# A change to a kernel

A Trainium2 kernel in Tile for eight cores. Each change is traced through the code before it is run; then its result is given, and at the end why.

## The inputs

From the reference program:

~~~python
kernel_name = 'mk_seq_preln_d1_jaxref_r8_d4477a'
~~~

The reference program's inputs, by name, type and shape, before any split over the cores:

~~~text
L0_attn_x: bfloat16 [1, 2048, 256]
L0_attn_Wq: bfloat16 [256, 2048]
L0_attn_Wk: bfloat16 [256, 512]
L0_attn_Wv: bfloat16 [256, 512]
L0_attn_Wo: bfloat16 [2048, 256]
L0_attn_gq: bfloat16 [128]
L0_attn_gk: bfloat16 [128]
L0_ffn_gate_w: bfloat16 [704, 256]
L0_ffn_up_w: bfloat16 [704, 256]
L0_ffn_down_w: bfloat16 [256, 704]
L0_ffn_gate_s: bfloat16 [704]
L0_ffn_up_s: bfloat16 [704]
L0_ffn_down_s: bfloat16 [256]
~~~

## The kernel

This version passes the check below.

~~~python
import concourse.bass as bass
import concourse.tile as tile
from concourse import mybir
BF = mybir.dt.bfloat16
F32 = mybir.dt.float32
ACT = mybir.ActivationFunctionType
OP = mybir.AluOpType
GROUPS = [list(range(8))]
EPS_LN = 1e-5
EPS_RMS = 1e-6
NT = 16
PIECES = [[2, 3, 4, 5, 6, 7], [8, 9, 10, 11, 12, 13, 14, 15], [0, 1]]
CHUNKS = [1, 2, 3, 4, 5, 6, 7, 0]
def input_shard_spec():
    cores = ("core_a", "core_b", "hbm")
    return {
        "L0_attn_Wq": (None, cores),
        "L0_attn_Wk": (None, ("core_a", "core_b")),
        "L0_attn_Wv": (None, ("core_a", "core_b")),
    }
def kernel(tc, ins, outs):
    nc = tc.nc
    x = ins["L0_attn_x"]
    out = outs[0]
    from contextlib import ExitStack
    with ExitStack() as ctx:
        const = ctx.enter_context(tc.sbuf_pool(name="const", bufs=1))
        work = ctx.enter_context(tc.sbuf_pool(name="work", bufs=2))
        pwork = ctx.enter_context(tc.sbuf_pool(name="pwork", bufs=4))
        psS = ctx.enter_context(tc.psum_pool(name="psS", bufs=2))
        psO = ctx.enter_context(tc.psum_pool(name="psO", bufs=1))
        psM = ctx.enter_context(tc.psum_pool(name="psM", bufs=2))
        x_sb = const.tile([128, NT, 256], BF, name="x_sb")
        xv = x[0].rearrange("(t p) c -> p t c", p=128)
        nc.sync.dma_start(x_sb[:, 0:2, :], xv[:, 0:2, :])
        wqkv = const.tile([128, 2, 4, 128], BF, name="wqkv")
        nc.scalar.dma_start(wqkv[:, :, 0:2, :], ins["L0_attn_Wq"].rearrange("(c p) (h d) -> p c h d", p=128, d=128))
        nc.sync.dma_start(x_sb[:, 2:4, :], xv[:, 2:4, :])
        nc.scalar.dma_start(wqkv[:, :, 2, :], ins["L0_attn_Wk"].rearrange("(c p) d -> p c d", p=128))
        nc.scalar.dma_start(wqkv[:, :, 3, :], ins["L0_attn_Wv"].rearrange("(c p) d -> p c d", p=128))
        gvec = const.tile([128, 2], BF, name="gvec")
        nc.gpsimd.dma_start(gvec[:, 0:1], ins["L0_attn_gq"].rearrange("(p o) -> p o", o=1))
        nc.gpsimd.dma_start(gvec[:, 1:2], ins["L0_attn_gk"].rearrange("(p o) -> p o", o=1))
        for a, b in ((4, 8), (8, 12), (12, 16)):
            nc.sync.dma_start(x_sb[:, a:b, :], xv[:, a:b, :])
        sv = const.tile([128, 2, 6], BF, name="sv")
        nc.gpsimd.memset(sv[:], 0.0)
        graw = const.tile([128, 6, 256], BF, name="graw")
        uraw = const.tile([128, 6, 256], BF, name="uraw")
        draw = const.tile([128, 2, 768], BF, name="draw")
        dsv = const.tile([128, 2], BF, name="dsv")
        for w, dst, k in (("gate", graw, 0), ("up", uraw, 1)):
            nc.gpsimd.memset(dst[64:128, 5, :], 0.0)
            W = ins[f"L0_ffn_{w}_w"]
            nc.sync.dma_start(dst[:, 0:5, :], W[0:640, :].rearrange("(t p) c -> p t c", p=128))
            nc.sync.dma_start(dst[0:64, 5, :], W[640:704, :])
            s = ins[f"L0_ffn_{w}_s"]
            nc.gpsimd.dma_start(sv[:, k, 0:5], s[0:640].rearrange("(t p) -> p t", p=128))
            nc.gpsimd.dma_start(sv[0:64, k, 5:6], s[640:704].rearrange("(p o) -> p o", o=1))
        nc.gpsimd.memset(draw[:, :, 704:768], 0.0)
        nc.sync.dma_start(draw[:, :, 0:704], ins["L0_ffn_down_w"].rearrange("(c p) i -> p c i", p=128))
        nc.gpsimd.dma_start(dsv[:], ins["L0_ffn_down_s"].rearrange("(c p) -> p c", p=128))
        wo = const.tile([128, 16, 256], BF, name="wo")
        nc.sync.dma_start(wo[:], ins["L0_attn_Wo"].rearrange("(k p) c -> p k c", p=128))
        pid = nc.sync.partition_id()
        xown = []
        for i, tiles in enumerate(PIECES):
            xo = const.tile([16 * len(tiles), 256], BF, name=f"xown{i}")
            for k, t in enumerate(tiles):
                nc.sync.dma_start(xo[16 * k : 16 * k + 16, :], x[0, bass.ds(pid * 16 + t * 128, 16), :])
            xown.append(xo)
        ident = const.tile([128, 128], BF, name="ident")
        nc.gpsimd.memset(ident[:], 0.0)
        nc.gpsimd.affine_select(out=ident[:], in_=ident[:], compare_op=OP.not_equal, fill=1.0, base=0,
                                pattern=[[-1, 128]], channel_multiplier=1)
        mhalf = const.tile([128, 4], F32, name="mhalf")
        nc.gpsimd.memset(mhalf[:], -0.5)
        g2 = const.tile([128, 1], F32, name="g2")
        nc.vector.tensor_tensor(g2[:], gvec[:, 0:1], gvec[:, 1:2], OP.mult)
        qT = const.tile([128, 2, 2048], BF, name="qT")
        kT = const.tile([128, 2048], BF, name="kT")
        qkv = const.tile([128, NT, 4, 130], BF, name="qkv")
        nc.gpsimd.memset(qkv[:, :, 3, 128:129], 1.0)
        def prep(u):
            xc = work.tile([128, 2, 256], BF, name="xc")
            mv = work.tile([128, 2, 2], F32, name="mv")
            e1 = work.tile([128, 2], F32, name="e1")
            r4 = work.tile([128, 2, 4], F32, name="r4")
            ss = work.tile([128, 2, 4], F32, name="ss")
            for i in range(2):
                t = 2 * u + i
                st = work.tile([128, 6], F32, name="st", bufs=4)
                nc.vector.bn_stats(st[:], x_sb[:, t, :])
                nc.vector.bn_aggr(mv[:, i, :], st[:])
                nc.vector.tensor_scalar(xc[:, i, :], x_sb[:, t, :], mv[:, i, 0:1], None, OP.subtract)
            nc.vector.tensor_scalar(e1[:], mv[:, :, 1], EPS_LN, EPS_RMS, OP.add, OP.mult)
            nc.vector.tensor_scalar(ss[:, :, 3], mv[:, :, 1], EPS_LN, None, OP.add)
            xtp = psM.tile([128, 2, 256], BF, name="m")
            for c in range(2):
                for i in range(2):
                    nc.tensor.transpose(xtp[:, c, 128 * i : 128 * i + 128], xc[:, i, 128 * c : 128 * c + 128], ident[:])
            xT = work.tile([128, 2, 256], BF, name="xT")
            nc.vector.tensor_copy(xT[:], xtp[:])
            for i in range(2):
                t = 2 * u + i
                qp = psM.tile([128, 4, 128], F32, name="m")
                for c in range(2):
                    nc.tensor.matmul(qp[:], lhsT=xT[:, c, 128 * i : 128 * i + 128], rhs=wqkv[:, c], start=c == 0, stop=c == 1)
                for j in range(3):
                    junk = work.tile([128, 128], BF, name="junk")
                    nc.scalar.activation(junk[:], qp[:, j, :], ACT.Square, scale=128.0 ** -0.5, accum_out=ss[:, i, j : j + 1])
                nc.vector.tensor_scalar(ss[:, i, 0:3], ss[:, i, 0:3], e1[:, i : i + 1], None, OP.add)
                nc.gpsimd.tensor_tensor(r4[:, i, :], ss[:, i, :], mhalf[:], OP.pow)
                nc.vector.tensor_tensor(qkv[:, t, :, 0:128], qp[:], r4[:, i, :].unsqueeze(2).to_broadcast([128, 4, 128]), OP.mult)
            tp = psM.tile([128, 3, 256], BF, name="m")
            for j in range(3):
                for i in range(2):
                    nc.tensor.transpose(tp[:, j, 128 * i : 128 * i + 128], qkv[:, 2 * u + i, j, 0:128], ident[:])
            nc.vector.tensor_copy(qT[:, :, 256 * u : 256 * u + 256], tp[:, 0:2, :])
            nc.vector.tensor_scalar(kT[:, 256 * u : 256 * u + 256], tp[:, 2, :], g2[:], None, OP.mult)
        osb = [const.tile([128, len(t), 256], BF, name=f"osb{i}") for i, t in enumerate(PIECES)]
        where = {t: (i, k) for i, ts in enumerate(PIECES) for k, t in enumerate(ts)}
        def att(c):
            op = psO.tile([128, 2, 512], F32, name="o")
            q0 = 256 * c
            pend = []
            def pv(p, pt):
                for j in range(2):
                    kt = 2 * p + j
                    base = 512 * j
                    qts = [1] if (p == c and j == 1) else [0, 1]
                    for h in range(2):
                        for qt in qts:
                            if len(qts) == 1:
                                l = pt[:, base + 128 * h : base + 128 * h + 128]
                            else:
                                l = pt[:, base + 256 * h + 128 * qt : base + 256 * h + 128 * qt + 128]
                            last = 2 * c + qt
                            nc.tensor.matmul(op[:, qt, 129 * h : 129 * h + 129], lhsT=l, rhs=qkv[:, kt, 3, 0:129],
                                             start=kt == 0 and h == 0, stop=kt == last and h == 1, skip_group_check=True)
            for p in range(c + 1):
                s = psS.tile([128, 1024], F32, name="s")
                pt = pwork.tile([128, 1024], BF, name="pt")
                for j in range(2):
                    kt = 2 * p + j
                    lk = kT[:, 128 * kt : 128 * kt + 128]
                    if p == c and j == 1:
                        nc.tensor.matmul(s[:, 512:768].rearrange("p (h q) -> p h q", h=2), lhsT=lk,
                                         rhs=qT[:, :, q0 + 128 : q0 + 256], start=True, stop=True)
                    else:
                        nc.tensor.matmul(s[:, 512 * j : 512 * j + 512].rearrange("p (h q) -> p h q", h=2), lhsT=lk,
                                         rhs=qT[:, :, q0 : q0 + 256], start=True, stop=True)
                n = 768 if p == c else 1024
                nc.scalar.activation(pt[:, 0:n], s[:, 0:n], ACT.Exp, scale=128.0 ** -0.5)
                if p == c:
                    d0 = pt[:, 0:512].rearrange("p (h q) -> p h q", h=2)[:, :, 0:128]
                    d1 = pt[:, 512:768].rearrange("p (h q) -> p h q", h=2)
                    for d in (d0, d1):
                        nc.gpsimd.affine_select(out=d, in_=d, compare_op=OP.is_ge, fill=0.0, base=0,
                                                pattern=[[0, 2], [1, 128]], channel_multiplier=-1)
                pend.append((p, pt))
                if len(pend) > 1:
                    pv(*pend.pop(0))
            for e in pend:
                pv(*e)
            r = work.tile([128, 2, 2], F32, name="r")
            ov = op[:, :, 0:258].rearrange("p t (h e) -> p t h e", h=2)
            nc.vector.reciprocal(r[:], ov[:, :, :, 128])
            i, k = where[2 * c]
            dst = osb[i][:, k : k + 2, :].rearrange("p t (h d) -> p t h d", h=2)
            nc.vector.tensor_tensor(dst, ov[:, :, :, 0:128], r[:].unsqueeze(3).to_broadcast([128, 2, 2, 128]), OP.mult)
        rcv = [const.tile([16 * len(t), 8, 256], BF, name=f"rcv{i}") for i, t in enumerate(PIECES)]
        fin = [const.tile([128, len(t), 256], BF, name=f"fin{i}") for i, t in enumerate(PIECES)]
        def exchange(i):
            with tc.collective(replica_groups=GROUPS, shared_outs=[rcv[i][:]], sems=1) as cc:
                inc = cc.remote_dma_broadcast_einops(rcv[i][:], osb[i][:], remote_sem=cc.sems[0],
                                                     rearrange="R (S a) t c -> S (t a) R c")
                cc.wait_inc(cc.sems[0], inc, acquire=[rcv[i][:]])
        gT = const.tile([128, 2, 768], BF, name="gT")
        uT = const.tile([128, 2, 768], BF, name="uT")
        dT = const.tile([128, 6, 256], BF, name="dT")
        def weights():
            for k, (raw, T) in enumerate(((graw, gT), (uraw, uT))):
                for t in range(6):
                    nc.gpsimd.tensor_scalar(raw[:, t, :], raw[:, t, :], sv[:, k, t : t + 1], None, OP.mult)
                for c in range(2):
                    ps = psM.tile([128, 768], BF, name="m")
                    for t in range(6):
                        nc.tensor.transpose(ps[:, 128 * t : 128 * t + 128], raw[:, t, 128 * c : 128 * c + 128], ident[:])
                    nc.scalar.copy(T[:, c, :], ps[:])
            for c in range(2):
                nc.gpsimd.tensor_scalar(draw[:, c, :], draw[:, c, :], dsv[:, c : c + 1], None, OP.mult)
                ps = psM.tile([128, 768], BF, name="m")
                for t in range(6):
                    nc.tensor.transpose(ps[:, 128 * t : 128 * t + 128], draw[:, c, 128 * t : 128 * t + 128], ident[:])
                nc.vector.tensor_copy(dT[:, :, 128 * c : 128 * c + 128], ps[:].rearrange("p (t h) -> p t h", t=6))
        def post(i):
            n = 16 * len(PIECES[i])
            oT = work.tile([128, 16, n], BF, name=f"oT{i}", bufs=1)
            for half in range(2):
                ps = psM.tile([128, 8, n], BF, name="m")
                for k in range(8):
                    kk = 8 * half + k
                    nc.tensor.transpose(ps[:, k, :], rcv[i][:, kk // 2, 128 * (kk % 2) : 128 * (kk % 2) + 128], ident[0:n, 0:n])
                nc.vector.tensor_copy(oT[:, 8 * half : 8 * half + 8, :], ps[:])
            yp = psM.tile([n, 256], F32, name="m")
            for k in range(16):
                nc.tensor.matmul(yp[:], lhsT=oT[:, k, :], rhs=wo[:, k, :], start=k == 0, stop=k == 15)
            x2 = work.tile([n, 256], F32, name=f"x2{i}", bufs=1)
            nc.vector.tensor_tensor(x2[:], yp[:], xown[i][:], OP.add)
            st = work.tile([n, 6], F32, name="st2")
            m2 = work.tile([n, 2], F32, name="m2")
            r2 = work.tile([n, 1], F32, name="r2")
            nc.vector.bn_stats(st[:], x2[:])
            nc.vector.bn_aggr(m2[:], st[:])
            nc.vector.tensor_scalar(r2[:], m2[:, 1:2], EPS_LN, None, OP.add)
            nc.gpsimd.tensor_tensor(r2[:], r2[:], mhalf[0:n, 0:1], OP.pow)
            xn = work.tile([n, 256], BF, name=f"xn2{i}", bufs=1)
            nc.vector.tensor_scalar(xn[:], x2[:], m2[:, 0:1], r2[:], OP.subtract, OP.mult)
            ps = psM.tile([128, 2, n], BF, name="m")
            for c in range(2):
                nc.tensor.transpose(ps[:, c, :], xn[:, 128 * c : 128 * c + 128], ident[0:n, 0:n])
            xnT = work.tile([128, 2, n], BF, name=f"xnT{i}", bufs=1)
            nc.vector.tensor_copy(xnT[:], ps[:])
            hT = work.tile([128, 6, n], BF, name=f"hT{i}", bufs=1)
            for lo, hi in ((0, 3), (3, 6)):
                gp = psM.tile([128, 3, n], F32, name="m")
                up = psM.tile([128, 3, n], F32, name="m")
                for T, ps in ((gT, gp), (uT, up)):
                    for t in range(lo, hi):
                        for c in range(2):
                            nc.tensor.matmul(ps[:, t - lo, :], lhsT=T[:, c, 128 * t : 128 * t + 128], rhs=xnT[:, c, :],
                                             start=c == 0, stop=c == 1)
                th = work.tile([128, 3, n], F32, name=f"th{i}", bufs=2)
                nc.scalar.activation(th[:], gp[:], ACT.Tanh, scale=0.5)
                a = work.tile([128, 3, n], F32, name=f"a{i}", bufs=2)
                nc.vector.scalar_tensor_tensor(a[:], th[:], 1.0, gp[:], OP.add, OP.mult)
                nc.vector.scalar_tensor_tensor(hT[:, lo:hi, :], a[:], 0.5, up[:], OP.mult, OP.mult)
            dp = psM.tile([n, 256], F32, name="m")
            for t in range(6):
                nc.tensor.matmul(dp[:], lhsT=hT[:, t, :], rhs=dT[:, t, :], start=t == 0, stop=t == 5)
            y = work.tile([n, 256], BF, name=f"y{i}", bufs=1)
            nc.vector.tensor_tensor(y[:], dp[:], x2[:], OP.add)
            with tc.collective(replica_groups=GROUPS, shared_outs=[fin[i][:]], sems=1) as cc:
                inc = cc.remote_dma_broadcast_einops(fin[i][:], y[:], remote_sem=cc.sems[0],
                                                     repeat="R (t a) c -> S (R a) t c", sizes={"a": 16})
                cc.wait_inc(cc.sems[0], inc, acquire=[fin[i][:]])
            t0, t1 = PIECES[i][0], PIECES[i][-1] + 1
            nc.sync.dma_start(out[0].rearrange("(t p) c -> p t c", p=128)[:, t0:t1, :], fin[i][:])
        prep(0)
        done = 1
        for c in CHUNKS:
            while done <= c:
                prep(done)
                done += 1
            if c == 3:
                weights()
            att(c)
            if c == 3:
                exchange(0)
            if c == 6:
                post(0)
            if c == 7:
                exchange(1)
        exchange(2)
        post(1)
        post(2)
~~~

## The check

Each version is built for the chip and then run in the instruction-level simulator with its race detector on. The run must end, and the outputs must be finite and agree with the reference within bounds. A version can fail by a data race, a semaphore race, a deadlock, NaN or inf, wrong values, a read of memory that it has not written, or a refusal by the build. The simulator fills memory that was never written with NaN and refuses most reads of bytes that still belong to an earlier tile. Tile gives a tile its slot at its first write; tiles of one tag take their slots in the order in which the code first writes them, while other ready work may be reordered; a deadlock over slots is found when the kernel is built.

## Change 1, to the kernel above

~~~diff
--- before.py
+++ after.py
@@ -1,3 +1,4 @@
+from contextlib import ExitStack
 import concourse.bass as bass
 import concourse.tile as tile
 from concourse import mybir
@@ -5,11 +6,12 @@
 F32 = mybir.dt.float32
 ACT = mybir.ActivationFunctionType
 OP = mybir.AluOpType
+ET = mybir.EngineType
 GROUPS = [list(range(8))]
 EPS_LN = 1e-5
 EPS_RMS = 1e-6
 NT = 16
-PIECES = [[2, 3, 4, 5, 6, 7], [8, 9, 10, 11, 12, 13, 14, 15], [0, 1]]
+PIECES = [[2, 3, 4, 5, 6, 7], [8, 9, 10, 11, 12, 13], [14, 15, 0, 1]]
 CHUNKS = [1, 2, 3, 4, 5, 6, 7, 0]
 def input_shard_spec():
     cores = ("core_a", "core_b", "hbm")
@@ -22,14 +24,13 @@
     nc = tc.nc
     x = ins["L0_attn_x"]
     out = outs[0]
-    from contextlib import ExitStack
     with ExitStack() as ctx:
         const = ctx.enter_context(tc.sbuf_pool(name="const", bufs=1))
-        work = ctx.enter_context(tc.sbuf_pool(name="work", bufs=2))
-        pwork = ctx.enter_context(tc.sbuf_pool(name="pwork", bufs=4))
-        psS = ctx.enter_context(tc.psum_pool(name="psS", bufs=2))
+        work = ctx.enter_context(tc.sbuf_pool(name="work", bufs=3))
+        pwork = ctx.enter_context(tc.sbuf_pool(name="pwork", bufs=6))
+        psS = ctx.enter_context(tc.psum_pool(name="psS", bufs=3))
         psO = ctx.enter_context(tc.psum_pool(name="psO", bufs=1))
-        psM = ctx.enter_context(tc.psum_pool(name="psM", bufs=2))
+        psM = ctx.enter_context(tc.psum_pool(name="psM", bufs=3))
         x_sb = const.tile([128, NT, 256], BF, name="x_sb")
         xv = x[0].rearrange("(t p) c -> p t c", p=128)
         nc.sync.dma_start(x_sb[:, 0:2, :], xv[:, 0:2, :])
@@ -43,23 +44,22 @@
         nc.gpsimd.dma_start(gvec[:, 1:2], ins["L0_attn_gk"].rearrange("(p o) -> p o", o=1))
         for a, b in ((4, 8), (8, 12), (12, 16)):
             nc.sync.dma_start(x_sb[:, a:b, :], xv[:, a:b, :])
-        sv = const.tile([128, 2, 6], BF, name="sv")
-        nc.gpsimd.memset(sv[:], 0.0)
         graw = const.tile([128, 6, 256], BF, name="graw")
         uraw = const.tile([128, 6, 256], BF, name="uraw")
         draw = const.tile([128, 2, 768], BF, name="draw")
-        dsv = const.tile([128, 2], BF, name="dsv")
-        for w, dst, k in (("gate", graw, 0), ("up", uraw, 1)):
+        grow = const.tile([128, 768], BF, name="grow")
+        urow = const.tile([128, 768], BF, name="urow")
+        drow = const.tile([128, 256], BF, name="drow")
+        for w, dst, row in (("gate", graw, grow), ("up", uraw, urow)):
             nc.gpsimd.memset(dst[64:128, 5, :], 0.0)
+            nc.gpsimd.memset(row[:, 704:768], 0.0)
             W = ins[f"L0_ffn_{w}_w"]
             nc.sync.dma_start(dst[:, 0:5, :], W[0:640, :].rearrange("(t p) c -> p t c", p=128))
             nc.sync.dma_start(dst[0:64, 5, :], W[640:704, :])
-            s = ins[f"L0_ffn_{w}_s"]
-            nc.gpsimd.dma_start(sv[:, k, 0:5], s[0:640].rearrange("(t p) -> p t", p=128))
-            nc.gpsimd.dma_start(sv[0:64, k, 5:6], s[640:704].rearrange("(p o) -> p o", o=1))
+            nc.sync.dma_start(row[:, 0:704], ins[f"L0_ffn_{w}_s"][:].unsqueeze(0).to_broadcast([128, 704]))
         nc.gpsimd.memset(draw[:, :, 704:768], 0.0)
         nc.sync.dma_start(draw[:, :, 0:704], ins["L0_ffn_down_w"].rearrange("(c p) i -> p c i", p=128))
-        nc.gpsimd.dma_start(dsv[:], ins["L0_ffn_down_s"].rearrange("(c p) -> p c", p=128))
+        nc.sync.dma_start(drow[:], ins["L0_ffn_down_s"][:].unsqueeze(0).to_broadcast([128, 256]))
         wo = const.tile([128, 16, 256], BF, name="wo")
         nc.sync.dma_start(wo[:], ins["L0_attn_Wo"].rearrange("(k p) c -> p k c", p=128))
         pid = nc.sync.partition_id()
@@ -76,12 +76,13 @@
         mhalf = const.tile([128, 4], F32, name="mhalf")
         nc.gpsimd.memset(mhalf[:], -0.5)
         g2 = const.tile([128, 1], F32, name="g2")
-        nc.vector.tensor_tensor(g2[:], gvec[:, 0:1], gvec[:, 1:2], OP.mult)
-        qT = const.tile([128, 2, 2048], BF, name="qT")
-        kT = const.tile([128, 2048], BF, name="kT")
-        qkv = const.tile([128, NT, 4, 130], BF, name="qkv")
-        nc.gpsimd.memset(qkv[:, :, 3, 128:129], 1.0)
+        qT = [const.tile([128, 2, 256], BF, name=f"qT{u}") for u in range(8)]
+        kT = [const.tile([128, 256], BF, name=f"kT{u}") for u in range(8)]
+        qkv = [const.tile([128, 4, 130], BF, name=f"qkv{t}") for t in range(NT)]
+        for t in range(NT):
+            nc.gpsimd.memset(qkv[t][:, 3, 128:129], 1.0)
         def prep(u):
+            early = u < 3
             xc = work.tile([128, 2, 256], BF, name="xc")
             mv = work.tile([128, 2, 2], F32, name="mv")
             e1 = work.tile([128, 2], F32, name="e1")
@@ -95,15 +96,23 @@
                 nc.vector.tensor_scalar(xc[:, i, :], x_sb[:, t, :], mv[:, i, 0:1], None, OP.subtract)
             nc.vector.tensor_scalar(e1[:], mv[:, :, 1], EPS_LN, EPS_RMS, OP.add, OP.mult)
             nc.vector.tensor_scalar(ss[:, :, 3], mv[:, :, 1], EPS_LN, None, OP.add)
+            if u == 0:
+                nc.vector.tensor_tensor(g2[:], gvec[:, 0:1], gvec[:, 1:2], OP.mult)
+            yield
             xtp = psM.tile([128, 2, 256], BF, name="m")
-            for c in range(2):
-                for i in range(2):
+            for i in range(2):
+                for c in range(2):
                     nc.tensor.transpose(xtp[:, c, 128 * i : 128 * i + 128], xc[:, i, 128 * c : 128 * c + 128], ident[:])
             xT = work.tile([128, 2, 256], BF, name="xT")
-            nc.vector.tensor_copy(xT[:], xtp[:])
-            for i in range(2):
-                t = 2 * u + i
+            if early:
+                nc.scalar.copy(xT[:], xtp[:])
+            else:
+                nc.vector.tensor_copy(xT[:], xtp[:])
+            yield
+            qps = []
+            for i in range(2):
                 qp = psM.tile([128, 4, 128], F32, name="m")
+                qps.append(qp)
                 for c in range(2):
                     nc.tensor.matmul(qp[:], lhsT=xT[:, c, 128 * i : 128 * i + 128], rhs=wqkv[:, c], start=c == 0, stop=c == 1)
                 for j in range(3):
@@ -111,64 +120,54 @@
                     nc.scalar.activation(junk[:], qp[:, j, :], ACT.Square, scale=128.0 ** -0.5, accum_out=ss[:, i, j : j + 1])
                 nc.vector.tensor_scalar(ss[:, i, 0:3], ss[:, i, 0:3], e1[:, i : i + 1], None, OP.add)
                 nc.gpsimd.tensor_tensor(r4[:, i, :], ss[:, i, :], mhalf[:], OP.pow)
-                nc.vector.tensor_tensor(qkv[:, t, :, 0:128], qp[:], r4[:, i, :].unsqueeze(2).to_broadcast([128, 4, 128]), OP.mult)
+                yield
+            for i in range(2):
+                nc.vector.tensor_tensor(qkv[2 * u + i][:, :, 0:128], qps[i][:],
+                                        r4[:, i, :].unsqueeze(2).to_broadcast([128, 4, 128]), OP.mult)
+            yield
             tp = psM.tile([128, 3, 256], BF, name="m")
-            for j in range(3):
-                for i in range(2):
-                    nc.tensor.transpose(tp[:, j, 128 * i : 128 * i + 128], qkv[:, 2 * u + i, j, 0:128], ident[:])
-            nc.vector.tensor_copy(qT[:, :, 256 * u : 256 * u + 256], tp[:, 0:2, :])
-            nc.vector.tensor_scalar(kT[:, 256 * u : 256 * u + 256], tp[:, 2, :], g2[:], None, OP.mult)
+            for i in range(2):
+                for j in range(3):
+                    nc.tensor.transpose(tp[:, j, 128 * i : 128 * i + 128], qkv[2 * u + i][:, j, 0:128], ident[:])
+            if early:
+                nc.scalar.copy(qT[u][:], tp[:, 0:2, :])
+            else:
+                nc.vector.tensor_copy(qT[u][:], tp[:, 0:2, :])
+            nc.vector.tensor_scalar(kT[u][:], tp[:, 2, :], g2[:], None, OP.mult)
+            yield
         osb = [const.tile([128, len(t), 256], BF, name=f"osb{i}") for i, t in enumerate(PIECES)]
         where = {t: (i, k) for i, ts in enumerate(PIECES) for k, t in enumerate(ts)}
-        def att(c):
-            op = psO.tile([128, 2, 512], F32, name="o")
-            q0 = 256 * c
-            pend = []
-            def pv(p, pt):
-                for j in range(2):
-                    kt = 2 * p + j
-                    base = 512 * j
-                    qts = [1] if (p == c and j == 1) else [0, 1]
-                    for h in range(2):
-                        for qt in qts:
-                            if len(qts) == 1:
-                                l = pt[:, base + 128 * h : base + 128 * h + 128]
-                            else:
-                                l = pt[:, base + 256 * h + 128 * qt : base + 256 * h + 128 * qt + 128]
-                            last = 2 * c + qt
-                            nc.tensor.matmul(op[:, qt, 129 * h : 129 * h + 129], lhsT=l, rhs=qkv[:, kt, 3, 0:129],
-                                             start=kt == 0 and h == 0, stop=kt == last and h == 1, skip_group_check=True)
-            for p in range(c + 1):
-                s = psS.tile([128, 1024], F32, name="s")
-                pt = pwork.tile([128, 1024], BF, name="pt")
-                for j in range(2):
-                    kt = 2 * p + j
-                    lk = kT[:, 128 * kt : 128 * kt + 128]
-                    if p == c and j == 1:
-                        nc.tensor.matmul(s[:, 512:768].rearrange("p (h q) -> p h q", h=2), lhsT=lk,
-                                         rhs=qT[:, :, q0 + 128 : q0 + 256], start=True, stop=True)
-                    else:
-                        nc.tensor.matmul(s[:, 512 * j : 512 * j + 512].rearrange("p (h q) -> p h q", h=2), lhsT=lk,
-                                         rhs=qT[:, :, q0 : q0 + 256], start=True, stop=True)
-                n = 768 if p == c else 1024
-                nc.scalar.activation(pt[:, 0:n], s[:, 0:n], ACT.Exp, scale=128.0 ** -0.5)
-                if p == c:
-                    d0 = pt[:, 0:512].rearrange("p (h q) -> p h q", h=2)[:, :, 0:128]
-                    d1 = pt[:, 512:768].rearrange("p (h q) -> p h q", h=2)
-                    for d in (d0, d1):
-                        nc.gpsimd.affine_select(out=d, in_=d, compare_op=OP.is_ge, fill=0.0, base=0,
-                                                pattern=[[0, 2], [1, 128]], channel_multiplier=-1)
-                pend.append((p, pt))
-                if len(pend) > 1:
-                    pv(*pend.pop(0))
-            for e in pend:
-                pv(*e)
-            r = work.tile([128, 2, 2], F32, name="r")
-            ov = op[:, :, 0:258].rearrange("p t (h e) -> p t h e", h=2)
-            nc.vector.reciprocal(r[:], ov[:, :, :, 128])
-            i, k = where[2 * c]
-            dst = osb[i][:, k : k + 2, :].rearrange("p t (h d) -> p t h d", h=2)
-            nc.vector.tensor_tensor(dst, ov[:, :, :, 0:128], r[:].unsqueeze(3).to_broadcast([128, 2, 2, 128]), OP.mult)
+        otile = {}
+        def emit_s(c, kt):
+            s = psS.tile([128, 512], F32, name="s")
+            pt = pwork.tile([128, 512], BF, name="pt")
+            lk = kT[kt // 2][:, 128 * (kt % 2) : 128 * (kt % 2) + 128]
+            n = 128 if kt == 2 * c + 1 else 256
+            sv = s[:, 0 : 2 * n].rearrange("p (h q) -> p h q", h=2)
+            nc.tensor.matmul(sv, lhsT=lk, rhs=qT[c][:, :, 256 - n : 256], start=True, stop=True)
+            nc.scalar.activation(pt[:, 0 : 2 * n], s[:, 0 : 2 * n], ACT.Exp, scale=128.0 ** -0.5)
+            if kt >= 2 * c:
+                d = pt[:, 0 : 2 * n].rearrange("p (h q) -> p h q", h=2)[:, :, 0:128]
+                nc.gpsimd.affine_select(out=d, in_=d, compare_op=OP.is_ge, fill=0.0, base=0,
+                                        pattern=[[0, 2], [1, 128]], channel_multiplier=-1)
+            return pt
+        def emit_pv(c, kt, pt):
+            n = 128 if kt == 2 * c + 1 else 256
+            for qt in (1,) if n == 128 else (0, 1):
+                if kt == 0:
+                    otile[c, qt] = psO.tile([128, 2, 256], F32, name=f"o{qt}")
+                o = otile[c, qt].rearrange("p a b -> p (a b)") if False else otile[c, qt]
+                last = kt == 2 * c + qt
+                for h in range(2):
+                    off = n * h + (128 * qt if n == 256 else 0)
+                    nc.tensor.matmul(o[:, h, 0:129], lhsT=pt[:, off : off + 128], rhs=qkv[kt][:, 3, 0:129],
+                                     start=kt == 0 and h == 0, stop=last and h == 1, skip_group_check=True)
+                if last:
+                    r = work.tile([128, 2], F32, name="r")
+                    nc.vector.reciprocal(r[:], o[:, :, 128])
+                    i, k = where[2 * c + qt]
+                    dst = osb[i][:, k, :].rearrange("p (h d) -> p h d", h=2)
+                    nc.vector.tensor_tensor(dst, o[:, :, 0:128], r[:].unsqueeze(2).to_broadcast([128, 2, 128]), OP.mult)
         rcv = [const.tile([16 * len(t), 8, 256], BF, name=f"rcv{i}") for i, t in enumerate(PIECES)]
         fin = [const.tile([128, len(t), 256], BF, name=f"fin{i}") for i, t in enumerate(PIECES)]
         def exchange(i):
@@ -180,20 +179,20 @@
         uT = const.tile([128, 2, 768], BF, name="uT")
         dT = const.tile([128, 6, 256], BF, name="dT")
         def weights():
-            for k, (raw, T) in enumerate(((graw, gT), (uraw, uT))):
-                for t in range(6):
-                    nc.gpsimd.tensor_scalar(raw[:, t, :], raw[:, t, :], sv[:, k, t : t + 1], None, OP.mult)
+            for raw, row, T in ((graw, grow, gT), (uraw, urow, uT)):
                 for c in range(2):
                     ps = psM.tile([128, 768], BF, name="m")
                     for t in range(6):
                         nc.tensor.transpose(ps[:, 128 * t : 128 * t + 128], raw[:, t, 128 * c : 128 * c + 128], ident[:])
-                    nc.scalar.copy(T[:, c, :], ps[:])
+                    nc.vector.tensor_tensor(T[:, c, :], ps[:], row[:], OP.mult)
+                    yield
             for c in range(2):
-                nc.gpsimd.tensor_scalar(draw[:, c, :], draw[:, c, :], dsv[:, c : c + 1], None, OP.mult)
-                ps = psM.tile([128, 768], BF, name="m")
+                ps = psM.tile([128, 6, 128], BF, name="m")
                 for t in range(6):
-                    nc.tensor.transpose(ps[:, 128 * t : 128 * t + 128], draw[:, c, 128 * t : 128 * t + 128], ident[:])
-                nc.vector.tensor_copy(dT[:, :, 128 * c : 128 * c + 128], ps[:].rearrange("p (t h) -> p t h", t=6))
+                    nc.tensor.transpose(ps[:, t, :], draw[:, c, 128 * t : 128 * t + 128], ident[:])
+                nc.vector.tensor_tensor(dT[:, :, 128 * c : 128 * c + 128], ps[:],
+                                        drow[:, 128 * c : 128 * c + 128].unsqueeze(1).to_broadcast([128, 6, 128]), OP.mult)
+                yield
         def post(i):
             n = 16 * len(PIECES[i])
             oT = work.tile([128, 16, n], BF, name=f"oT{i}", bufs=1)
@@ -203,6 +202,7 @@
                     kk = 8 * half + k
                     nc.tensor.transpose(ps[:, k, :], rcv[i][:, kk // 2, 128 * (kk % 2) : 128 * (kk % 2) + 128], ident[0:n, 0:n])
                 nc.vector.tensor_copy(oT[:, 8 * half : 8 * half + 8, :], ps[:])
+                yield
             yp = psM.tile([n, 256], F32, name="m")
             for k in range(16):
                 nc.tensor.matmul(yp[:], lhsT=oT[:, k, :], rhs=wo[:, k, :], start=k == 0, stop=k == 15)
@@ -215,6 +215,7 @@
             nc.vector.bn_aggr(m2[:], st[:])
             nc.vector.tensor_scalar(r2[:], m2[:, 1:2], EPS_LN, None, OP.add)
             nc.gpsimd.tensor_tensor(r2[:], r2[:], mhalf[0:n, 0:1], OP.pow)
+            yield
             xn = work.tile([n, 256], BF, name=f"xn2{i}", bufs=1)
             nc.vector.tensor_scalar(xn[:], x2[:], m2[:, 0:1], r2[:], OP.subtract, OP.mult)
             ps = psM.tile([128, 2, n], BF, name="m")
@@ -222,6 +223,7 @@
                 nc.tensor.transpose(ps[:, c, :], xn[:, 128 * c : 128 * c + 128], ident[0:n, 0:n])
             xnT = work.tile([128, 2, n], BF, name=f"xnT{i}", bufs=1)
             nc.vector.tensor_copy(xnT[:], ps[:])
+            yield
             hT = work.tile([128, 6, n], BF, name=f"hT{i}", bufs=1)
             for lo, hi in ((0, 3), (3, 6)):
                 gp = psM.tile([128, 3, n], F32, name="m")
@@ -236,6 +238,7 @@
                 a = work.tile([128, 3, n], F32, name=f"a{i}", bufs=2)
                 nc.vector.scalar_tensor_tensor(a[:], th[:], 1.0, gp[:], OP.add, OP.mult)
                 nc.vector.scalar_tensor_tensor(hT[:, lo:hi, :], a[:], 0.5, up[:], OP.mult, OP.mult)
+                yield
             dp = psM.tile([n, 256], F32, name="m")
             for t in range(6):
                 nc.tensor.matmul(dp[:], lhsT=hT[:, t, :], rhs=dT[:, t, :], start=t == 0, stop=t == 5)
@@ -245,23 +248,72 @@
                 inc = cc.remote_dma_broadcast_einops(fin[i][:], y[:], remote_sem=cc.sems[0],
                                                      repeat="R (t a) c -> S (R a) t c", sizes={"a": 16})
                 cc.wait_inc(cc.sems[0], inc, acquire=[fin[i][:]])
-            t0, t1 = PIECES[i][0], PIECES[i][-1] + 1
-            nc.sync.dma_start(out[0].rearrange("(t p) c -> p t c", p=128)[:, t0:t1, :], fin[i][:])
-        prep(0)
-        done = 1
-        for c in CHUNKS:
-            while done <= c:
-                prep(done)
-                done += 1
-            if c == 3:
-                weights()
-            att(c)
-            if c == 3:
-                exchange(0)
-            if c == 6:
-                post(0)
-            if c == 7:
-                exchange(1)
-        exchange(2)
-        post(1)
-        post(2)
+            ov = out[0].rearrange("(t p) c -> p t c", p=128)
+            k = 0
+            tiles = PIECES[i]
+            while k < len(tiles):
+                e = k + 1
+                while e < len(tiles) and tiles[e] == tiles[e - 1] + 1:
+                    e += 1
+                nc.sync.dma_start(ov[:, tiles[k] : tiles[k] + e - k, :], fin[i][:, k:e, :])
+                k = e
+            yield
+        steps = [(c, kt) for c in CHUNKS for kt in range(2 * c + 2)]
+        fill = {}
+        def at(c, gens, first=0, last=None):
+            fill.setdefault(c, []).append((gens, first, last))
+        def zipped(*gens):
+            gens = list(gens)
+            while gens:
+                for g in list(gens):
+                    if next(g, "end") == "end":
+                        gens.remove(g)
+                    else:
+                        yield
+        def count(kind):
+            return {"prep": 6, "weights": 6, "post": 8}[kind]
+        with tc.manual_schedule(engines={ET.PE, ET.Activation, ET.DVE, ET.Pool}):
+            preps = {u: prep(u) for u in range(8)}
+            for g in (0, 1, 0, 1, 0, 1, 0, 1, 0, 1, 2, 0, 1):
+                next(preps[g], None)
+            plan = {
+                1: [(preps[2], 5)],
+                2: [(preps[3], 6)],
+                3: [(preps[4], 6)],
+                4: [(preps[5], 6)],
+                5: [(preps[6], 6), ("w", 6)],
+                6: [(preps[7], 6)],
+                7: [("p0", 8)],
+                0: [],
+            }
+            named = {"w": weights(), "p0": post(0), "p1": post(1), "p2": post(2)}
+            pend = []
+            def flush(n):
+                while len(pend) > n:
+                    emit_pv(*pend.pop(0))
+            for c in CHUNKS:
+                ns = 2 * c + 2
+                items = []
+                for g, k in plan[c]:
+                    g = named[g] if isinstance(g, str) else g
+                    items += [g] * k
+                usable = max(1, ns - 1)
+                emitted = 0
+                for kt in range(ns):
+                    pend.append((c, kt, emit_s(c, kt)))
+                    want = min(len(items), -(-len(items) * (kt + 1) // usable))
+                    while emitted < want:
+                        next(items[emitted], None)
+                        emitted += 1
+                    flush(2)
+                if c == 4:
+                    exchange(0)
+                if c == 7:
+                    flush(2)
+            flush(0)
+            exchange(1)
+            exchange(2)
+            for _ in named["p1"]:
+                pass
+            for _ in named["p2"]:
+                pass
~~~

### Trace

1. The diff in order.
   - `ExitStack` import moves; `ET` is new.
   - `PIECES` becomes 6, 6 and 4 tiles, the last being `[14, 15, 0, 1]`.
   - Pools: `work` 3, `pwork` 6, `psS` 3, `psM` 3.
   - `sv`/`dsv` go; broadcast rows `grow`, `urow`, `drow` arrive.
   - `qT`, `kT`, `qkv` become lists of tiles.
   - `prep` becomes a generator with six yields and holds both `qp` tiles in `qps`.
   - `att` becomes `emit_s`/`emit_pv` per key tile, with tags `o0` and `o1`.
   - `weights` and `post` become generators; the output DMA is split into runs.
   - The driver runs inside `tc.manual_schedule(engines={ET.PE, ET.Activation, ET.DVE, ET.Pool})`.

2. PSUM space. `s` is 512 F32, one 2 KiB bank, times 3. `o0` and `o1` are [128, 2, 256] F32, one bank each. The largest `m` is [128, 4, 128] F32, one bank, times 3. The sum is 3 + 2 + 3 = 8, exactly the eight banks in the Trainium skill's PSUM page. It fits with none spare.

3. Scale rows. `row[:, 0:704]` comes from a broadcast DMA and 704:768 from a memset, so all 768 are written. `T[:, c, :]` has intermediate index i on the free axis and is multiplied by `row[i]`, which matches scaling weight row i. `dT[:, t, h]` is multiplied by `drow[h]`, which matches down row h. One PSUM and one SBUF input on the vector engine is legal.

4. Attention indices. For c = 1, kt = 0..3: n = 256, 256, 256, 128. The mask is applied at kt = 2 (first query half) and kt = 3, both diagonal. In `emit_pv`, kt = 3 has off = 128·h and touches only qt = 1; kt = 2 has `last` true for qt = 0, kt = 3 for qt = 1. Chunk 7 masks kt = 14 and 15; chunk 0 masks 0 and 1. `start` is set only at kt = 0, h = 0; it clears the bits of the whole bank, so h = 1 overwrites its own columns. Values hold.

5. Exchanges and readers. `exchange(0)` follows c == 4, and at most the last two steps of chunk 4 are pending, so tiles 2..7 are in `osb0`. `exchange(1)` and `exchange(2)` follow `flush(0)`. `post` yields seven times and gets 8 `next` calls, so `post(0)` finishes in chunk 7; `weights` yields six times in chunk 5, earlier. For piece 2 the loop writes out 14..15 from `fin[2][:, 0:2]`, then 0..1 from `fin[2][:, 2:4]`. This agrees with `xown`, which is filled per tile in list order.

6. Availability of prep results. Chunk 1 needs `qT[1]`, `kT[0]`, `kT[1]`. The opening list `(0, 1, 0, 1, 0, 1, 0, 1, 0, 1, 2, 0, 1)` advances preps 0 and 1 six times each, prep 2 once. `plan[1]` gives prep 2 its remaining five. Each chunk's prep ends before the chunk that reads it.

7. Question: do three `m` slots suffice during the opening list? The first psM writers, in code order, are:
   - prep 0 second step: `xtp0`; prep 1 second step: `xtp1`;
   - prep 0 third step: `qp00`; prep 1 third step: `qp10`;
   - prep 0 fourth step: `qp01`; prep 1 fourth step: `qp11`.
   `xtp0` takes a slot, `xtp1` a second, `qp00` the third. `qp10` takes `xtp0`'s slot, freed by `nc.scalar.copy(xT[:], xtp[:])`. `qp01` takes `xtp1`'s in the same way. `qp11` then needs a slot while `qp00`, `qp10` and `qp01` hold all three.

8. Who frees `qp00`? Its last reader is `nc.vector.tensor_tensor(qkv[2 * u + i][:, :, 0:128], qps[i][:], ...)`, which stands after the fourth step's yield. In the opening list that is prep 0's fifth step, emitted after prep 1's fourth step. In the former code this read stood directly after the `pow`, inside the same i loop, so a `qp` was released before the next one was needed.

9. Can that read run before `qp11` is written? Its data are ready: `qp00` and `r4[:, 0, :]` of prep 0 come earlier. The order on the vector engine is:
   - prep 1 fourth step: `nc.vector.tensor_scalar(ss[:, i, 0:3], ss[:, i, 0:3], e1[:, i : i + 1], None, OP.add)` with i = 1;
   - then prep 0 fifth step: the `tensor_tensor` reading `qp00`.
   The first reads `ss` filled by `nc.scalar.activation(junk[:], qp[:, j, :], ACT.Square, ...)` on `qp11`. That waits for the matmul into `qp11`, which waits for a slot. Under code order the cycle is: matmul `qp11` → release of `qp00` → `tensor_tensor` → preceding `tensor_scalar` → Square on `qp11` → matmul `qp11`.

10. Does anything break the cycle? Freeing `qp10` or `qp01` does not help: both are likewise read last by fifth steps, `qp10` by prep 1's own, still later. The vector queue is strict FIFO in the Trainium skill's tensor engine page, so an issued `tensor_scalar` cannot be overtaken. Only a scheduler moving the `qkv` multiply ahead would avoid it. The block names PE, Activation, DVE and Pool under `manual_schedule`, whose meaning is not printed; its evident sense is that these engines keep the written order. If it were only a hint, the multiply could be moved ahead and the cycle would vanish.

11. Later stretches. From chunk 1 on, one prep at a time holds two `qp` tiles, released at its fifth step, and `tp` follows. In chunk 5 prep 6's six items come before the six of `weights`. `post` holds `gp` and `up` together, then one. Three slots serve all of these, so the excess is confined to the paired opening.

12. Other rings. `xc`, `mv`, `e1`, `r4` and `ss` have three slots: preps 0, 1 and 2 take one each, and prep 3 starts after prep 2 ends. `pt` has six slots against at most three pending. `s` is freed by the Exp before the third following step. `o0` is rewritten at a new chunk's kt = 0, after the previous chunk's `reciprocal` and multiply were emitted. None of these closes a cycle.

13. Weighing. Values, space and indices hold. The one fault is four live `m` tiles in three slots, with the release behind a dependent instruction on the vector engine. It is certain if the manual block fixes code order, and it would be met at the build. The remaining doubt is the unprinted behaviour of `manual_schedule`. The forecast is a deadlock over psM slots.

Verdict before the run: it deadlocks (chance of passing: 13 in 100).

### Result

The version deadlocked.

~~~text
concourse.bass_interp.DeadlockException: Deadlock detected!
Tile m_315 (needed by I-316, InstMatmult from kernel.py::117) is waiting for a slot of tag 'm' (without tag= or offset=, a tile's tag is its name) of pool 'psM' (bufs=3); all of that tag's slots are held by m_282, m_293, m_304.
If the tiles on a line above must be live at the same time, raise bufs= for their tag or give some of them another tag.
Core 0, ins I-317, InstMatmult from kernel.py::117 deadlocked waiting for instruction I-316, InstMatmult from kernel.py::117 to start in instruction I-317
Core 0, ins I-319, InstActivation from kernel.py::120 deadlocked waiting for instruction I-317, InstMatmult from kernel.py::117 to complete in instruction I-319
Core 0, ins I-321, InstActivation from kernel.py::120 deadlocked waiting for instruction I-317, InstMatmult from kernel.py::117 to complete in instruction I-321
Core 0, ins I-321, InstActivation from kernel.py::120 deadlocked waiting for instruction I-319, InstActivation from kernel.py::120 to start in instruction I-321
Core 0, ins I-323, InstActivation from kernel.py::120 deadlocked waiting for instruction I-321, InstActivation from kernel.py::120 to start in instruction I-323
Core 0, ins I-324, InstTensorScalarPtr from kernel.py::121 deadlocked waiting for instruction I-319, InstActivation from kernel.py::120 to complete in instruction I-324
Core 0, ins I-324, InstTensorScalarPtr from kernel.py::121 deadlocked waiting for instruction I-321, InstActivation from kernel.py::120 to complete in instruction I-324
Core 0, ins I-324, InstTensorScalarPtr from kernel.py::121 deadlocked waiting for instructi
~~~

## Why change 1 failed

Another version passed the same check. Against the failing version:

~~~diff
--- before.py
+++ after.py
@@ -274,7 +274,7 @@
             return {"prep": 6, "weights": 6, "post": 8}[kind]
         with tc.manual_schedule(engines={ET.PE, ET.Activation, ET.DVE, ET.Pool}):
             preps = {u: prep(u) for u in range(8)}
-            for g in (0, 1, 0, 1, 0, 1, 0, 1, 0, 1, 2, 0, 1):
+            for g in (0, 0, 0, 1, 0, 0, 1, 0, 1, 1, 2, 1, 1):
                 next(preps[g], None)
             plan = {
                 1: [(preps[2], 5)],
~~~

The opening list `(0, 1, 0, 1, 0, 1, 0, 1, 0, 1, 2, 0, 1)` advances preps 0 and 1 in turn. By code order the tag `m` is first written as the two `xtp`, then prep 0's first `qp`, prep 1's first, prep 0's second and prep 1's second. The two `xtp` slots are freed by `nc.scalar.copy(xT[:], xtp[:])`, so three `qp` tiles then fill all of `bufs=3`. They are likely m_282, m_293 and m_304, and the fourth is m_315.

A `qp` is released by the multiply into `qkv`, which the change moved behind another `yield`. Prep 0's multiply now follows prep 1's `nc.vector.tensor_scalar(ss[:, i, 0:3], ...)` on the vector engine. That instruction (likely I-324) waits for the Square activations, these for the matmul I-317, and that for I-316, which needs the slot. That tiles of a tag are first written in code order comes from the check's text. That the vector engine keeps the written order is read from the `tc.manual_schedule` line and is not stated in the check. The message shows the slot wait and the chain up to I-324, and is cut off before the multiply.

The passing kernel had only two `psM` slots, but ran preps one at a time and multiplied directly after each `pow`.

The repair's list emits prep 0's multiply before prep 1's `xtp`. At most three `m` tiles are then live and each release precedes the next need, so the cycle is cured.

On a chip. The build stops while the instructions are being ordered, so no program exists and nothing reaches a chip.

The trace in hindsight. The forecast was right, by the true cause. Steps 7 to 9 decided it: four `qp` tiles in three slots, with the release behind the fourth's own `tensor_scalar`. Recounted: six yields in `prep`, six in `weights`, seven in `post`; eight banks in PSUM; three pending `pt` against six slots. Step 10 rested on a guess about `manual_schedule`, whose meaning is not printed. The result settles that the multiply was not moved ahead. Step 11's claim that the excess is confined to the opening agrees with the passing version, which changes only that list. No second fault was named.

To carry over. When generators that share a PSUM tag are interleaved under a fixed engine order, list the first writes of that tag in emission order. Check that the last read releasing each slot is emitted before any instruction that depends on the tile needing it.
